# A change to a kernel

A Trainium2 kernel in raw Bass. Each change is traced through the code before it is run; then its result is given, and at the end why.

## The inputs

From the reference program:

~~~python
kernel_name = 'mk_sandwich_d1_jaxref_r4_f94bd4'
~~~

The reference program's inputs, by name, type and shape:

~~~text
L0_attn_hidden_states: float32 [4, 1024, 256]
L0_attn_Wq: float32 [256, 256]
L0_attn_Wk: float32 [256, 256]
L0_attn_Wv: float32 [256, 256]
L0_attn_Wb: float32 [4, 256]
L0_attn_conv_q: float32 [256, 4]
L0_attn_conv_k: float32 [256, 4]
L0_attn_conv_v: float32 [256, 4]
L0_attn_fir_s: float32 [4, 64, 3]
L0_attn_fir_m: float32 [4, 64, 15]
L0_attn_fir_l: float32 [4, 64, 63]
L0_attn_gate_w: float32 [4, 5, 256]
L0_attn_gate_b: float32 [4, 5]
L0_attn_log_temp: float32 [4, 1]
L0_attn_eps_param: float32 [4, 1]
L0_attn_norm_w: float32 [64]
L0_attn_Wo: float32 [256, 256]
L0_ffn_W_r: float32 [256, 256]
L0_ffn_W_k: float32 [256, 256]
L0_ffn_W_v: float32 [256, 256]
L0_ffn_mu_r: float32 [256]
L0_ffn_mu_k: float32 [256]
~~~

## The kernel

This version passes the check below. Parts that the changes do not touch are left out, as marked.

~~~python
from contextlib import ExitStack
import concourse.bass as bass
from concourse import mybir
F32 = mybir.dt.float32
ALU = mybir.AluOpType
ACT = mybir.ActivationFunctionType
AX = mybir.AxisListType.X
P = 128
B, L, D, H = 4, 1024, 256, 4
DK = D // H
C = 64
N = L // C
HALVES = D // P
PAIRS = H // 2
U = PAIRS * B
G4 = B
G5 = G4 + 1
BLK = B * N
TAPS = 4
PAD = TAPS - 1
LP = L + PAD
NG = 6
MS0 = 48
# ... lines 24 to 30 stand in the diff
C_R, C_ID, C_LOW, C_UP, C_NM1, C_HS, C_LV = 0, 64, 192, 256, 320, 384, 386
NCONST = C_LV + C * NL
NSMALL = 3 * HALVES * TAPS + 2 * HALVES + 1 + PAIRS * 5 + 2 * PAIRS
def build(nc, x, out, wgate, consts, smalls, wq, wk, wv, wo, wr, wfk, wfv, fl, fms):
    ctx = ExitStack()
    with ctx:
        def sb(name, shape):
            return ctx.enter_context(nc.sbuf_tensor(name, shape, F32))
        def sem(name):
            return ctx.enter_context(nc.semaphore(name))
        xnT_dram = nc.dram_tensor("xnT_scratch", (P, HALVES, B, LP), F32, kind="Internal").ap()
        v_dram = nc.dram_tensor("v_scratch", (N, P, U, DK), F32, kind="Internal").ap()
        cst = sb("cst", [P, NCONST])
        ident = cst[:, C_ID:C_ID + P]
        rstack = cst[:, C_R:C_R + C]
        low = cst[:, C_LOW:C_LOW + C]
        up = cst[:, C_UP:C_UP + C]
        negpairs = cst[:, C_NM1:C_NM1 + C]
        headsel = cst[:, C_HS:C_HS + 32]
        twice = cst[:, C_R:C_R + P]
        def level_mask(l):
            return cst[:, C_LV + C * l:C_LV + C * (l + 1)]
        w = {k: sb("w_" + k, [P, HALVES, D]) for k in ("q", "k", "v", "o", "r", "fk", "fv")}
        w_gate = sb("w_gate", [P, HALVES, H * NG])
        small = sb("small", [P, NSMALL])
        conv_w = small[:, 0:24].rearrange("p (i h k) -> p i h k", i=3, h=HALVES)
        mu = small[:, 24:28].rearrange("p (i h) -> p i h", i=2)
        norm_w = small[:, 28:29]
        gb = small[:, 29:39].rearrange("p (r g) -> p r g", r=PAIRS)
        inv_temp = small[:, 39:41]
        mix_eps = small[:, 41:43]
        neg_half = sb("neg_half", [P, U])
        powers = sb("powers", [P, 2, U])
        mix_scale = sb("mix_scale", [P, PAIRS])
        gates = sb("gates", [P, NG, PAIRS, BLK])
# ... lines 66 to 76 stand in the diff
                n *= k
            view = whole[:, at[0]:at[0] + n]
            at[0] += n
            if len(shape) == 2:
                return view.rearrange("p (a b) -> p a b", b=shape[1])
            if len(shape) == 3:
                return view.rearrange("p (a b c) -> p a b c", b=shape[1], c=shape[2])
            return view
        M_TILES = L // P
        SA = 2 * M_TILES * D + HALVES * LP + HALVES * (C + L) + N * PAIRS * DK
        seq = sb("seq", [P, SA])
        sa = [0]
        xa = carve(seq, sa, M_TILES, D)
        xna = carve(seq, sa, M_TILES, D)
        xnT = carve(seq, sa, HALVES, LP)
        vT = carve(seq, sa, HALVES, C + L)
        vb = carve(seq, sa, N, PAIRS, DK)
# ... lines 94 to 100 stand in the diff
        rs_a = sb("rs_a", [P, M_TILES])
        cva = sb("cva", [P, 2, 256])
        ac = [0]
        def take(*shape):
            return carve(arena, ac, *shape)
        xwin, v_c, cv, kq, sq = take(HALVES, B, C + PAD), take(U, DK), take(4, B, C), take(U, 2, C), take(2 * U, C)
        Mt, Mc, X2, rest = (take(U, C) for _ in range(4))
        Z, Pm = (take(2 * G5, C) for _ in range(2))
        vp, S, ut, ov, o1, o2, osq, oT = (take(U, DK) for _ in range(8))
        x_in, t1, x1, xn2, th, f2, t3, y_out = (take(2, D) for _ in range(8))
        xf = take(HALVES, B, C + 1)
        dx, xr, xk, rl, ka = (take(HALVES, B * C) for _ in range(5))
        ssel, rk = take(2, U), take(2, U)
        rr, d2, qs, oms, ro = (take(1, U) for _ in range(5))
        ss64 = take(4 * U)[0:C]
        bn, mv, ve, rs = take(3, 2, 6), take(3, 2, 2), take(3, 2), take(3, 2)
        assert ac[0] <= A_V + A_T and sc[0] <= SA
        bank = [ctx.enter_context(nc.psum_tensor(f"bank{i}", [P, 512], F32)) for i in range(8)]
        s = {n: sem(n) for n in (
            "consts_in", "weights_in", "half_set", "pads_set",
            "xa_in", "a_stats", "a_rs", "a_normed", "a_xT", "a_xT_out", "a_xT_stored", "a_proj",
# ... lines 122 to 128 stand in the diff
            "umm", "ut", "state", "omm", "S", "o1", "o2", "osq", "oms", "ro", "obd", "oT_mm", "oT",
            "ymm", "st1", "r1", "t1", "x1", "st2", "r2", "xn2", "xT", "halo", "xf", "dx", "mix",
            "rmm", "kmm", "th", "rl", "ka", "vmm", "f2", "st3", "r3", "t3", "y_out", "stored")}
        block = ctx.enter_context(nc.Block())
        x4 = x.rearrange("b (n t) c -> b n t c", t=C)
        out4 = out.rearrange("b (n t) c -> b n t c", t=C)
        UPPER = [slice(0, 32), slice(64, 96)]
        HH = [slice(0, 64), slice(64, 128)]
        N_W = 7 + 1 + 1
        def alone(eng):
            eng.nop(nofuse=True)
        def grp(g):
            return slice(G4 * g, G4 * g + G4)
        def padded(g):
            return slice(G5 * g, G5 * g + G4)
        def units(ap, k=C):
            return ap.rearrange("p (u k) -> p u k", k=k)
        @block.sync
        def _(sp):
            xam = [x[b].rearrange("(m p) c -> p m c", p=P) for b in range(B)]
            sp.dma_start(xa, xam[0]).then_inc(s["xa_in"], 16)
            sp.dma_start(cst[:, :], consts).then_inc(s["consts_in"], 16)
            for key, src in (("v", wv), ("q", wq), ("k", wk), ("o", wo), ("r", wr), ("fk", wfk), ("fv", wfv)):
# ... lines 152 to 169 stand in the diff
                sp.dma_start(xnT_dram[:, :, b, :], xnT).then_inc(s["a_xT_stored"], 16)
            def v_store(b):
                sp.wait_ge(s["a_vb"], b * 16 + 16)
                alone(sp)
                for pr in range(PAIRS):
                    sp.dma_start(v_dst[:, pr, b], vb[:, :, pr, :]).then_inc(s["a_vb_stored"], 16)
            def sequence(b):
                xT_store(b)
                sp.wait_ge(s["a_normed"], b * 8 + 8)
                alone(sp)
                sp.dma_start(xa, x_flat[:, b + 1]).then_inc(s["xa_in"], 16)
                v_store(b)
            sequence(0)
            with sp.Fori(1, B - 1) as b:
# ... lines 184 to 194 stand in the diff
                for hf in range(HALVES):
                    sp.dma_start(xwin[:, hf], xnT_dram[:, hf, :, bass.ds(n * C, C + PAD)]).then_inc(s["window_in"], 16)
            def values_in(n):
                sp.wait_ge(s["vp"], n * 1)
                alone(sp)
                sp.wait_ge(s["ov"], n * 2)
                alone(sp)
                sp.dma_start(v_c, v_dram[n]).then_inc(s["v_in"], 16)
            def rows_in(n):
                sp.wait_ge(s["x1"], n * 1)
                alone(sp)
                for bb in range(2):
                    for j in range(2):
                        sp.dma_start(x_in[HH[bb], j, :], x4[2 * j + bb, n]).then_inc(s["x_in"], 16)
            def rows_out(n):
                sp.wait_ge(s["y_out"], n * 1 + 1)
                alone(sp)
# ... lines 212 to 218 stand in the diff
            values_in(0)
            rows_in(0)
            window_in(1)
            values_in(1)
            def chunk_step(n):
                window_in(n + 2)
                values_in(n + 2)
                rows_in(n + 1)
                rows_out(n)
            chunk_step(0)
            with sp.Fori(1, N - 2) as n:
                chunk_step(n)
            rows_in(N - 1)
            rows_out(N - 2)
            rows_out(N - 1)
            sp.wait_ge(s["stored"], 64 * N)
        @block.gpsimd
        def _(pool):
            pool.memset(neg_half[:, :], -0.5).then_inc(s["half_set"], 1)
            pool.memset(powers[:, 0], 0.5).then_inc(s["half_set"], 1)
            pool.memset(powers[:, 1], -0.5).then_inc(s["half_set"], 1)
            pool.memset(xnT[:, :, 0:PAD], 0.0).then_inc(s["pads_set"], 1)
            pool.memset(vT[:, :, 0:C], 0.0).then_inc(s["pads_set"], 1)
            pool.memset(arena[:, A_V:A_V + A_T], 0.0).then_inc(s["toep_zero"], 1)
            half8 = neg_half[:, 0:U].rearrange("p (a u) -> p a u", a=1)
            pool.wait_ge(s["half_set"], 3)
            def sequence(b):
                pool.wait_ge(s["a_stats"], b * 3 + 3)
                pool.tensor_tensor(rs_a[:, :], ve_a[:, :], neg_half[:, 0:M_TILES], ALU.pow).then_inc(s["a_rs"], 1)
            sequence(0)
            with pool.Fori(1, B) as b:
                sequence(b)
            pool.wait_ge(s["a_win"], 8 * B)
            pool.wait_ge(s["a_gate"], B)
# ... lines 253 to 270 stand in the diff
            pool.memset(xf, 0.0).then_inc(s["state_zero"], 1)
            pool.memset(Z, 0.0).then_inc(s["pad_zero"], 1)
            pool.memset(Pm, 0.0).then_inc(s["pad_zero"], 1)
            pool.wait_ge(s["state_zero"], 1)
            def row_gate(g, n):
                return gates[:, g, :, :].rearrange("p r (b n) -> p (r b) n", n=N)[:, :, bass.ds(n, 1)]
            def norms(n):
                pool.wait_ge(s["ssel"], n * 2 + 2)
                pool.wait_ge(s["norms"], n * 2)
                pool.wait_ge(s["vp"], n * 1)
                pool.tensor_tensor(rk, ssel, powers[:, :, :], ALU.pow).then_inc(s["norms"], 1)
                pool.wait_ge(s["norms"], n * 2 + 1)
                pool.wait_ge(s["o1"], n * 1)
                pool.tensor_tensor(qs.rearrange("p a (u o) -> p (a u) o", o=1), row_gate(3, n),
                                   rk[:, 1].rearrange("p (u o) -> p u o", o=1), ALU.mult).then_inc(s["norms"], 1)
            def values(n):
# ... lines 287 to 289 left out
                pool.tensor_tensor(vp, v_c, rk[:, 0].rearrange("p (u o) -> p u o", o=1).broadcast_to((P, U, DK)),
                                   ALU.mult).then_inc(s["vp"], 1)
            def direct(n):
                pool.wait_ge(s["v_in"], n * 16 + 16)
                local = fir[:, :, :, :].rearrange("p d r (b n) -> p (r b) d n", n=N)[:, :, :, bass.ds(n, 1)]
                pool.wait_ge(s["o2"], n * 1)
                pool.tensor_tensor(ov, v_c, row_gate(4, n).broadcast_to((P, U, DK)), ALU.mult).then_inc(s["ov"], 1)
                pool.wait_ge(s["ov"], n * 2 + 1)
                ov4 = ov.rearrange("p u (d o) -> p u d o", o=1)
                pool.tensor_tensor(ov4, ov4, local, ALU.add).then_inc(s["ov"], 1)
            def power(n, src_sem, per, dst_sem, dst, src, k):
                pool.wait_ge(s[src_sem], n * per + per)
                pool.tensor_tensor(dst, src, half8 if k == U else neg_half[:, 0:k], ALU.pow).then_inc(s[dst_sem], 1)
# ... lines 303 to 307 left out
            def output(n):
                pool.wait_ge(s["t3"], n * 1 + 1)
                pool.wait_ge(s["stored"], n * 64)
                pool.tensor_tensor(y_out, t3, x1, ALU.add).then_inc(s["y_out"], 1)
# ... lines 312 to 335 left out
        def _(act):
            act.wait_ge(s["weights_in"], 16 * N_W)
            act.wait_ge(s["pads_set"], 2)
            def a_xT_out(b, q):
# ... lines 340 to 344 left out
                act.activation(xnT[:, :, PAD + 256 * q:PAD + 256 * q + 256],
                               bank[q % 2][:, :].rearrange("p (h t) -> p h t", h=HALVES), ACT.Copy).then_inc(s["a_xT_out"], 1)
            def a_tap(b, i):
                act.wait_ge(s["a_proj"], b * 8 + i + 1)
                act.wait_ge(s["a_vT"], b * 8 + (i - 1 if i >= 2 else 0))
                act.activation(cva[:, i % 2, :], bank[2 + i % 2][:, PAD:PAD + 256], ACT.Copy,
# ... lines 351 to 356 left out
            def a_win_out(b, i):
                act.wait_ge(s["a_win"], b * 8 + i + 1)
                act.activation(vwin[:, P * (i % 2):P * (i % 2) + P, bass.ds(b * N + 4 * (i // 2), 4)],
                               bank[4 + i % 2][:, :].rearrange("p (k c) -> p c k", k=4), ACT.Copy).then_inc(s["a_win_out"], 1)
            def a_vb(b, i):
                q, pr = i // 2, i % 2
                act.wait_ge(s["a_vb_stored"], b * 32)
                act.wait_ge(s["a_win"], b * 8 + i + 1)
                for hh in range(2):
                    act.activation(vb[HH[hh], 4 * q:4 * q + 4, pr, :], units(bank[4 + pr][64:128, :], P)[:, :, HH[hh]],
                                   ACT.Copy).then_inc(s["a_vb"], 1)
# ... lines 368 to 373 left out
                    if q < 2:
                        a_xT_out(b, q + 2)
                    a_silu(b, 2 * q)
                    a_silu(b, 2 * q + 1)
                    if q >= 1:
                        for i in (2 * q - 2, 2 * q - 1):
                            a_win_out(b, i)
                            a_vb(b, i)
                for i in (6, 7):
                    a_win_out(b, i)
                    a_vb(b, i)
            sequence(0)
            with act.Fori(1, B) as b:
                sequence(b)
            act.activation(inv_temp[:, :], inv_temp[:, :], ACT.Exp, scale=-1.0).then_inc(s["g_exp"], 1)
            act.wait_ge(s["a_gate_out"], 8 * B)
# ... lines 390 to 397 stand in the diff
                act.activation(cv[:, t], bank[t % 2][:, 0:B * (C + PAD)].rearrange("p (b t) -> p b t", b=B)[:, :, PAD:],
                               ACT.Copy, scale=conv_w[:, 1 - t // 2, t % 2, PAD:PAD + 1]).then_inc(s["tap"], 1)
            def silu(n, t):
                kind, g = t // 2, t % 2
                act.wait_ge(s["conv"], n * 12 + 3 * t + 3)
                act.wait_ge(s["gram"], n * 2)
                if kind == 0:
                    act.wait_ge(s["ktr"], n * 2)
                    act.wait_ge(s["ks_mm"], n * 1)
                else:
                    act.wait_ge(s["omm"], n * 1)
                act.wait_ge(s["square"], n * 4)
                for hh in range(2):
                    act.activation((kT_bd, qT_bd)[kind][HH[hh], grp(g), HH[hh]], cv[HH[hh], t], ACT.Silu).then_inc(s["bd"], 1)
                act.activation(kq[:, grp(g), kind, :], cv[:, t], ACT.Silu).then_inc(s["silu"], 1)
            def square(n, t):
# ... lines 414 to 418 left out
            def blocks(dst, src, g, done):
                for hh in range(2):
                    act.activation(dst[HH[hh], grp(g), HH[hh]], src[HH[hh]], ACT.Copy).then_inc(done, 1)
# ... lines 422 to 429 left out
            def kbd_out(n, g):
                act.wait_ge(s["state"], n * 1)
                act.wait_ge(s["ktr"], n * 2 + g + 1)
                act.activation(k_bd[:, grp(g), :], units(bank[g][:, :], P), ACT.Copy).then_inc(s["kbd"], 1)
            def u_out(n):
                act.wait_ge(s["umm"], n * 1 + 1)
                act.activation(ut, units(bank[4][:, :]), ACT.Copy).then_inc(s["ut"], 1)
            def state_out(n):
                act.wait_ge(s["state"], n * 1 + 1)
                act.wait_ge(s["omm"], n * 1 + 1)
                act.activation(S, units(bank[7][:, :]), ACT.Copy).then_inc(s["S"], 1)
# ... lines 441 to 443 left out
            def oT_out(n):
                act.wait_ge(s["oT_mm"], n * 1 + 1)
                act.activation(oT, units(bank[4][:, :]), ACT.Copy, scale=norm_w[:, 0:1]).then_inc(s["oT"], 1)
            def xf_out(n):
                act.wait_ge(s["xT"], n * 1 + 1)
                act.wait_ge(s["halo"], n * 1 + 1)
                for hf in range(HALVES):
                    act.activation(xf[:, hf, :, 1:], bank[4][:, 256 * hf:256 * hf + 256].rearrange("p (b t) -> p b t", b=B),
                                   ACT.Copy).then_inc(s["xf"], 1)
# ... lines 453 to 522 left out
        def _(dve):
            dve.wait_ge(s["weights_in"], 16 * N_W)
            dve.wait_ge(s["consts_in"], 16)
            def a_row_stats(b):
# ... lines 527 to 537 left out
                nc.vector.tensor_scalar(ve_a[:, :].rearrange("p (m o) -> p m o", o=1), mv_a[:, :, 1:2], EPS, None,
                                        ALU.add).then_inc(s["a_stats"], 1)
            def a_norm(b):
                dve.wait_ge(s["a_rs"], b * 1 + 1)
                dve.wait_ge(s["a_xT"], b * 4)
                for m in range(M_TILES):
                    nc.vector.tensor_scalar(xna[:, m, :], xa[:, m, :], mv_a[:, m, 0:1], rs_a[:, m:m + 1],
                                            ALU.subtract, ALU.mult).then_inc(s["a_normed"], 1)
            def a_conv(b, q):
                for j in range(PAD):
                    for i in range(2):
# ... lines 549 to 552 left out
                        nc.vector.scalar_tensor_tensor(cva[:, i, :], bank[2 + i][:, j:j + 256],
                                                       conv_w[:, 2, i, j:j + 1], cva[:, i, :],
                                                       ALU.mult, ALU.add).then_inc(s["a_conv"], 1)
            def a_gates(b):
                dve.wait_ge(s["a_gate"], b * 1 + 1)
                dst = gates.rearrange("p g r (b m two) -> p b g r m two", b=B, two=2)
                for par in range(2):
                    src = bank[6][HH[par], 0:M_TILES * H * NG].rearrange("p (m h g) -> p h g m", h=H, g=NG)
                    for hh in range(2):
                        for pr in range(PAIRS):
                            nc.vector.tensor_copy(dst[HH[hh], b, :, pr, :, par], src[:, 2 * pr + hh]).then_inc(s["a_gate_out"], 1)
# ... lines 564 to 578 left out
            def then(ins):
                steps[0] += 1
                ins.then_inc(s["g_step"], 1)
                dve.wait_ge(s["g_step"], steps[0])
            mixing = gates[:, 0:5]
            mx4 = gmax[:, :, :].rearrange("p r (w o) -> p o r w", o=1).broadcast_to((P, 5, PAIRS, BLK))
# ... lines 585 to 587 left out
            then(nc.vector.tensor_scalar(mix_scale[:, :], mix_eps[:, :], -5.0, 1.0, ALU.mult, ALU.add))
            for g in range(5):
                for pr in range(PAIRS):
                    last = nc.vector.tensor_scalar(gates[:, g, pr, :], gates[:, g, pr, :], gb[:, pr, g:g + 1],
                                                   inv_temp[:, pr:pr + 1], ALU.add, ALU.mult)
            then(last)
            then(nc.vector.tensor_reduce(gmax[:, :, :], mixing.rearrange("p g r w -> p r w g"), AX, ALU.max))
            then(nc.vector.tensor_tensor(mixing, mixing, mx4, ALU.subtract))
            assert steps[0] == G_SHIFTED
            dve.wait_ge(s["g_exp"], 3)
            then(nc.vector.tensor_reduce(gmax[:, :, :], mixing.rearrange("p g r w -> p r w g"), AX, ALU.add))
            then(nc.vector.reciprocal(gmax[:, :, :], gmax[:, :, :]))
            for pr in range(PAIRS):
                last = nc.vector.tensor_scalar(gmax[:, pr, :], gmax[:, pr, :], mix_scale[:, pr:pr + 1], None, ALU.mult)
            then(last)
            then(nc.vector.tensor_tensor(mixing, mixing, mx4, ALU.mult))
            for pr in range(PAIRS):
                last = nc.vector.tensor_scalar(mixing[:, :, pr, :], mixing[:, :, pr, :], mix_eps[:, pr:pr + 1], None, ALU.add)
            then(last)
# ... lines 607 to 628 stand in the diff
                size = LEVELS[l]
                if size == C // 2:
                    return ap[:, :, size:]
                return ap.rearrange("p u (k two s) -> p u k two s", two=2, s=size)[:, :, :, 1]
            def over(ap, u=G4):
                return ap.rearrange("p (o k) -> p o k", o=1).broadcast_to((ap.shape[0], u, C))
            def per_row(ap, g=None):
                v = ap.rearrange("p a (u o) -> p (a u) o", o=1)
                return v.broadcast_to((P, U, C)) if g is None else v[:, grp(g)].broadcast_to((P, G4, C))
            def conv(n, t):
                ps = bank[t % 2][:, 0:B * (C + PAD)].rearrange("p (b t) -> p b t", b=B)
                for j in range(PAD):
                    if j == 0:
                        dve.wait_ge(s["tap"], n * 4 + t + 1)
                    else:
                        dve.wait_ge(s["conv"], n * 12 + 3 * t + j)
                    nc.vector.scalar_tensor_tensor(cv[:, t], ps[:, :, j:j + C], conv_w[:, 1 - t // 2, t % 2, j:j + 1],
                                                   cv[:, t], ALU.mult, ALU.add).then_inc(s["conv"], 1)
            def sumsq_out(n):
                dve.wait_ge(s["sumsq"], n * 1 + 1)
                dve.wait_ge(s["both_mm"], n * 1)
                nc.vector.tensor_scalar(ss64.rearrange("p (a h) -> p a h", h=2),
                                        bank[1][0:C, :].rearrange("p (a w) -> p a w", w=32)[:, :, 0:2], L2EPS, None, ALU.add).then_inc(s["ss64"], 1)
            def norms_in(n):
# ... lines 653 to 656 left out
                for hh in range(2):
                    nc.vector.tensor_copy(ssel[HH[hh]].rearrange("p a (u o) -> p a u o", o=1),
                                          src[HH[hh], :, :, hh:hh + 1]).then_inc(s["ssel"], 1)
            def k_rate(n):
                dve.wait_ge(s["ssel"], n * 2 + 2)
                nc.vector.reciprocal(rr[:, 0], ssel[:, 0]).then_inc(s["rate"], 1)
                beta = gates[:, 5, :, :].rearrange("p r (b n) -> p (r b) n", n=N)[:, :, bass.ds(n, 1)]
                dve.wait_ge(s["rate"], n * 2 + 1)
                dve.wait_ge(s["zbd"], n * 4)
                nc.vector.tensor_tensor(d2.rearrange("p a (u o) -> p (a u) o", o=1), beta,
                                        rr.rearrange("p a (u o) -> p (a u) o", o=1), ALU.mult).then_inc(s["rate"], 1)
            def m_lower(n, g):
                dve.wait_ge(s["gram"], n * 2 + g + 1)
                dve.wait_ge(s["mc"], n * 2)
                nc.vector.tensor_tensor(Mt[:, grp(g)], units(bank[2 + g][:, :], P)[:, :, 0:C], over(low),
                                        ALU.mult).then_inc(s["mt"], 1)
            def m_scaled(n, g):
# ... lines 674 to 677 left out
                nc.vector.tensor_tensor(Mc[:, grp(g)], Mt[:, grp(g)], per_row(d2, g), ALU.mult).then_inc(s["mc"], 1)
            def x_first(n, g):
# ... lines 680 to 682 left out
                nc.vector.tensor_tensor(X2[:, grp(g)], Mc[:, grp(g)], over(negpairs), ALU.mult).then_inc(s["x2"], 1)
                dve.wait_ge(s["x2"], n * 4 + 2 * g + 1)
                nc.vector.tensor_tensor(X2[:, grp(g)], X2[:, grp(g)], over(rstack), ALU.add).then_inc(s["x2"], 1)
# ... lines 686 to 688 left out
            def at_parts(n, g):
                dve.wait_ge(s["gram"], n * 2 + g + 1)
                dve.wait_ge(s["omm"], n * 1)
                for hh in range(2):
                    nc.vector.tensor_tensor(atT_bd[HH[hh], grp(g), HH[hh]], units(bank[2 + g][HH[hh], :], P)[:, :, C:P],
                                            over(up[HH[hh]]), ALU.mult).then_inc(s["at"], 1)
            def p_masked(n, l, g):
                dve.wait_ge(s["mm1"], n * 2 * NL + 2 * l + g + 1)
                for q in UPPER if l == NL - 1 else (slice(0, P),):
                    last = nc.vector.tensor_tensor(changed(Pm[q, padded(g)], l),
                                                   changed(units(bank[2 + g][q, :], P)[:, :, 0:C], l),
                                                   changed(over(level_mask(l)[q]), l), ALU.mult)
# ... lines 701 to 707 left out
            def x_next(n, l, g):
                dve.wait_ge(s["z"], n * 12 + 2 * (l + 1) + g + 1)
                for hh in range(2):
                    nc.vector.transpose(X_bd[HH[hh], grp(g), HH[hh]], Z[HH[hh], padded(g)]).then_inc(s["xbd"], 1)
            def z_scaled(n, g):
                dve.wait_ge(s["z"], n * 12 + 10 + g + 1)
                dve.wait_ge(s["umm"], n * 1)
                for hh in range(2):
                    nc.vector.tensor_tensor(Z_bd[HH[hh], grp(g), HH[hh]], Z[HH[hh], padded(g)], per_row(d2, g)[HH[hh]],
                                            ALU.mult).then_inc(s["zbd"], 1)
# ... lines 718 to 722 left out
            def o_scaled(n):
# ... lines 724 to 726 left out
                nc.vector.tensor_tensor(o1, units(bank[5][:, :]), per_row(qs), ALU.mult).then_inc(s["o1"], 1)
            def o_summed(n):
# ... lines 729 to 731 left out
                nc.vector.tensor_tensor(o2, o1, ov, ALU.add).then_inc(s["o2"], 1)
            def o_meansq(n):
                dve.wait_ge(s["osq"], n * 1 + 1)
                nc.vector.tensor_reduce(oms[:, 0], osq, AX, ALU.add).then_inc(s["oms"], 1)
                dve.wait_ge(s["oms"], n * 2 + 1)
                nc.vector.tensor_scalar(oms[:, 0], oms[:, 0], 1.0 / DK, EPS, ALU.mult, ALU.add).then_inc(s["oms"], 1)
            def o_normed(n):
                dve.wait_ge(s["ro"], n * 1 + 1)
                for hh in range(2):
                    nc.vector.tensor_tensor(o_bd[HH[hh], :, HH[hh]], o2[HH[hh]], per_row(ro)[HH[hh]], ALU.mult).then_inc(s["obd"], 1)
            def row_stats(n, i, name, src, eps, normed):
# ... lines 743 to 753 left out
                nc.vector.tensor_scalar(ve[:, i].rearrange("p (j o) -> p j o", o=1), mv[:, i, :, 1:2], eps, None,
                                        ALU.add).then_inc(s[name], 1)
            def row_norm(n, i, dst, src, name):
                for j in range(2):
                    last = nc.vector.tensor_scalar(dst[:, j, :], src[:, j, :], mv[:, i, j, 0:1], rs[:, i, j:j + 1],
                                                   ALU.subtract, ALU.mult)
# ... lines 760 to 763 left out
            def residual(n):
# ... lines 765 to 770 left out
                nc.vector.tensor_tensor(x1, t1, x_in, ALU.add).then_inc(s["x1"], 1)
# ... lines 772 to 783 left out
            def mix(n, i, dst):
# ... lines 785 to 787 left out
                for hf in range(HALVES):
                    nc.vector.scalar_tensor_tensor(dst[:, hf].rearrange("p (b t) -> p b t", b=B),
                                                   dx[:, hf].rearrange("p (b t) -> p b t", b=B), mu[:, i, hf:hf + 1],
                                                   xf[:, hf, :, 0:C], ALU.mult, ALU.add).then_inc(s["mix"], 1)
            def ffn_out(n):
# ... lines 793 to 795 left out
                nc.vector.scalar_tensor_tensor(f2, th, 1.0, bank[6][:, :].rearrange("p (j c) -> p j c", j=2),
                                               ALU.add, ALU.mult).then_inc(s["f2"], 1)
# ... lines 798 to 930 left out
        def _(pe):
            mm = nc.tensor.matmul
            pe.wait_ge(s["consts_in"], 16)
            pe.wait_ge(s["weights_in"], 16 * N_W)
            def a_xT(b, q):
                pe.wait_ge(s["a_normed"], b * 8 + 2 * q + 2)
                pe.wait_ge(s["a_xT_out"], b * 4 + (q - 1 if q >= 1 else 0))
                for hf in range(HALVES):
                    for k in range(2):
                        last = nc.tensor.transpose(bank[q % 2][:, 256 * hf + P * k:256 * hf + P * k + P],
                                                   xna[:, 2 * q + k, P * hf:P * hf + P], ident)
                last.then_inc(s["a_xT"], 1)
            def a_proj(b, q):
                pe.wait_ge(s["a_xT_out"], b * 4 + q + 1)
                for oh in range(2):
                    i = 2 * q + oh
                    pe.wait_ge(s["a_conv"], b * 24 + (6 * (q - 1) + 5 + oh if i >= 2 else 0))
                    for kh in range(HALVES):
                        last = mm(bank[2 + oh][:, 0:PAD + 256], w["v"][:, kh, P * oh:P * oh + P],
                                  xnT[:, kh, 256 * q:256 * q + 256 + PAD], start=(kh == 0), stop=(kh == 1))
                    last.then_inc(s["a_proj"], 1)
            def a_win(b, i):
                q, pr = i // 2, i % 2
# ... lines 954 to 956 left out
                for k in range(4):
                    at_ = C * (4 * q + k)
                    last = nc.tensor.transpose(bank[4 + pr][:, P * k:P * k + P], vT[:, pr, at_:at_ + P], ident)
                last.then_inc(s["a_win"], 1)
            def a_gate(b):
                pe.wait_ge(s["a_gate_out"], b * 8)
                for m in range(M_TILES):
                    for kh in range(HALVES):
                        last = mm(bank[6][:, H * NG * m:H * NG * (m + 1)], xnT[:, kh, PAD + P * m:PAD + P * m + P],
# ... lines 966 to 973 left out
                a_win(b, 0)
                a_win(b, 1)
                a_xT(b, 3)
                a_proj(b, 2)
                a_win(b, 2)
                a_win(b, 3)
                a_proj(b, 3)
                a_win(b, 4)
                a_win(b, 5)
                a_gate(b)
                a_win(b, 6)
                a_win(b, 7)
            sequence(0)
            with pe.Fori(1, B) as b:
                sequence(b)
            pe.wait_ge(s["a_win_out"], 8 * B)
# ... lines 990 to 1013 stand in the diff
            def proj(n, kind, g):
                if kind == 0:
                    pe.wait_ge(s["window_in"], n * 32 + 32)
                    pe.wait_ge(s["kbd"], n * 2)
                else:
                    pe.wait_ge(s["conv"], n * 12 + 3 * g + 3)
                for kh in range(HALVES):
                    last = mm(bank[g][:, 0:B * (C + PAD)], w["kq"[kind]][:, kh, P * g:P * g + P],
                              xwin[:, kh], start=(kh == 0), stop=(kh == 1))
                last.then_inc(s["proj"], 1)
            def sumsq(n):
                pe.wait_ge(s["square"], n * 4 + 4)
                pe.wait_ge(s["conv"], n * 12 + 12)
                for a in range(2 * U):
                    last = mm(bank[1][0:C, 32 * a:32 * a + 32], sq[:, a], headsel, start=True, stop=True)
                last.then_inc(s["sumsq"], 1)
            def sums_twice(n):
                pe.wait_ge(s["ss64"], n * 1 + 1)
                mm(bank[1][:, 0:4 * U], twice[0:C, :], ss64, start=True, stop=True).then_inc(s["both_mm"], 1)
            def k_turn(n, g):
# ... lines 1034 to 1036 left out
                for u in range(G4):
                    last = nc.tensor.transpose(bank[g][:, P * u:P * u + P], kT_bd[:, G4 * g + u, :], ident)
                last.then_inc(s["ktr"], 1)
            def gram(n, g):
                pe.wait_ge(s["silu"], n * 4 + 4)
                pe.wait_ge(s["z"], n * 12)
                for u in range(G4):
                    last = mm(bank[2 + g][:, P * u:P * u + P], kT_bd[:, G4 * g + u, :], kq[:, G4 * g + u],
                              start=True, stop=True)
                last.then_inc(s["gram"], 1)
            def mz(n, l, g):
# ... lines 1048 to 1052 left out
                for u in range(G4):
                    if l == NL - 1:
                        for q in UPPER:
                            last = mm(bank[2 + g][q, P * u + 32:P * u + C], M_bd[:, G4 * g + u, q],
                                      Z[:, G5 * g + u, 32:C], start=True, stop=True)
                    else:
                        last = mm(bank[2 + g][:, P * u:P * u + P], M_bd[:, G4 * g + u, :],
                                  Z[:, G5 * g + u:G5 * g + u + 2, :], start=True, stop=True)
                last.then_inc(s["mm1"], 1)
            def zp(n, l, g):
# ... lines 1063 to 1067 left out
                for u in range(G4):
                    if l == NL - 1:
                        for q in UPPER:
                            last = mm(bank[2 + g][q, P * u + 32:P * u + C], X_bd[:, G4 * g + u, q],
                                      Pm[:, G5 * g + u, 32:C], start=True, stop=True)
                    else:
                        last = mm(bank[2 + g][:, P * u:P * u + P], X_bd[:, G4 * g + u, :],
                                  Pm[:, G5 * g + u:G5 * g + u + 2, :], start=True, stop=True)
                last.then_inc(s["mm2"], 1)
            def scan_k(n):
# ... lines 1078 to 1080 left out
                for u in range(U):
                    last = mm(bank[4][:, C * u:C * u + C], kT_bd[:, u, :], S[:, u, :], start=True, stop=True)
                last.then_inc(s["ks_mm"], 1)
            def scan_u(n):
                pe.wait_ge(s["zbd"], n * 4 + 4)
                pe.wait_ge(s["rest"], n * 1 + 1)
                for u in range(U):
                    last = mm(bank[4][:, C * u:C * u + C], Z_bd[:, u, :], rest[:, u, :], start=True, stop=True)
                last.then_inc(s["umm"], 1)
            def scan_state(n):
                pe.wait_ge(s["ut"], n * 1 + 1)
                pe.wait_ge(s["kbd"], n * 2 + 2)
                for u in range(U):
                    last = mm(bank[7][:, C * u:C * u + C], k_bd[:, u, :], ut[:, u, :], start=False, stop=False,
                              skip_group_check=True)
                last.then_inc(s["state"], 1)
            def scan_o(n):
# ... lines 1098 to 1102 left out
                for u in range(U):
                    mm(bank[5][:, C * u:C * u + C], qT_bd[:, u, :], S[:, u, :], start=True, stop=False)
                    last = mm(bank[5][:, C * u:C * u + C], atT_bd[:, u, :], ut[:, u, :], start=False, stop=True)
                last.then_inc(s["omm"], 1)
            def o_turn(n):
                pe.wait_ge(s["obd"], n * 2 + 2)
                for u in range(U):
                    last = mm(bank[4][:, C * u:C * u + C], o_bd[:, u, :], rstack, start=True, stop=True)
                last.then_inc(s["oT_mm"], 1)
            def tokens(lhs, wt, dst, k_first=0):
                for j in range(2):
                    for kh in range(HALVES):
                        last = mm(dst[:, 256 * j:256 * j + 256], lhs[:, kh, P * j:P * j + P], wt[:, kh, :],
                                  start=(kh == 0), stop=(kh == 1))
                return last
            def y_rows(n):
                pe.wait_ge(s["oT"], n * 1 + 1)
                pe.wait_ge(s["o1"], n * 1 + 1)
                tokens(oT.rearrange("p (r b) t -> p r (b t)", r=PAIRS), w["o"], bank[5]).then_inc(s["ymm"], 1)
            def x_turn(n):
                pe.wait_ge(s["xn2"], n * 1 + 1)
                pe.wait_ge(s["oT"], n * 1 + 1)
                for hf in range(HALVES):
                    for j in range(2):
                        last = nc.tensor.transpose(bank[4][:, 256 * hf + P * j:256 * hf + P * j + P],
                                                   xn2[:, j, P * hf:P * hf + P], ident)
                last.then_inc(s["xT"], 1)
            def ffn_k(n):
                pe.wait_ge(s["mix"], n * 4 + 2)
                pe.wait_ge(s["t1"], n * 1 + 1)
                for oh in range(2):
                    for kh in range(HALVES):
                        last = mm(bank[5][:, 256 * oh:256 * oh + 256], w["fk"][:, kh, P * oh:P * oh + P], xk[:, kh, :],
# ... lines 1136 to 1230 left out
def constants():
    import numpy as np
    c = np.zeros((P, NCONST), np.float32)
    i = np.arange(P) % C
    j = np.arange(C)
    c[:, C_ID:C_ID + P] = np.eye(P)
    c[:, C_R:C_R + C] = i[:, None] == j[None, :]
    c[:, C_LOW:C_LOW + C] = i[:, None] > j[None, :]
    c[:, C_UP:C_UP + C] = i[:, None] <= j[None, :]
    c[:, C_NM1:C_NM1 + C] = -1.0 * ((i[:, None] // 2 == j[None, :] // 2) & (i[:, None] > j[None, :]))
    for l, size in enumerate(LEVELS):
        same = i[:, None] // (2 * size) == j[None, :] // (2 * size)
        c[:, C_LV + C * l:C_LV + C * (l + 1)] = same & (i[:, None] // size % 2 == 0) & (j[None, :] // size % 2 == 1)
    c[:, C_HS] = np.arange(P) < C
    c[:, C_HS + 1] = np.arange(P) >= C
    return c
def kernel(**inputs):
    import numpy as np
# ... lines 1249 to 1260 stand in the diff
        "x": g["attn_hidden_states"],
        "wgate": np.concatenate([g["attn_gate_w"], g["attn_Wb"][:, None, :]], axis=1).reshape(H * NG, D).T,
        "consts": constants(),
        "wq": g["attn_Wq"].T, "wk": g["attn_Wk"].T, "wv": g["attn_Wv"].T, "wo": g["attn_Wo"].T,
        "wr": g["ffn_W_r"].T, "wfk": g["ffn_W_k"].T, "wfv": g["ffn_W_v"].T,
        "smalls": np.concatenate([
            *(g[k].reshape(HALVES, P, TAPS).transpose(1, 0, 2).reshape(P, -1) for k in ("attn_conv_q", "attn_conv_k", "attn_conv_v")),
            *(g[k].reshape(HALVES, P).T for k in ("ffn_mu_r", "ffn_mu_k")),
            np.tile(g["attn_norm_w"], 2)[:, None],
            *(per_head(g[k]) for k in ("attn_gate_b", "attn_log_temp", "attn_eps_param"))], axis=1),
        "fl": padded(g["attn_fir_l"]),
        "fms": np.stack([padded(g["attn_fir_m"]), padded(g["attn_fir_s"])]),
    }
    arrays = {k: np.ascontiguousarray(v) for k, v in arrays.items()}
    nc = bacc.Bacc("TRN2", target_bir_lowering=False, num_devices=1)
    a = {k: nc.dram_tensor(k, v.shape, F32, kind="ExternalInput").ap() for k, v in arrays.items()}
    out = nc.dram_tensor("out", (B, L, D), F32, kind="ExternalOutput").ap()
    build(nc, a["x"], out, *(a[k] for k in (
        "wgate", "consts", "smalls", "wq", "wk", "wv", "wo", "wr", "wfk", "wfv", "fl", "fms")))
    r = run_bass_kernel_spmd(nc, [arrays], core_ids=[0])
    return r.results[0]["out"]
~~~

## The check

Each version is built for the chip and then run in the instruction-level simulator with its race detector on. The run must end, and the outputs must be finite and agree with the reference within bounds. A version can fail by a data race, a semaphore race, a deadlock, NaN or inf, wrong values, a read of memory that it has not written, or a refusal by the build. The simulator fills memory that was never written with NaN and refuses most reads of bytes that still belong to an earlier tile.

## Change 1, to the kernel above

~~~diff
--- before.py
+++ after.py
@@ -24,7 +24,11 @@
 ROWS = 2 * P - C
 LEVELS = (2, 4, 8, 16, 32)
 NL = len(LEVELS)
-GC = 64
+GC = 32
+NF = 3
+TILES = D // 4
+PER = GC // 4
+ROW = NF * C
 FG = D // GC
 EPS, L2EPS = 1e-5, 1e-6
 G_SHIFTED, G_STEPS = 5, 11
@@ -66,11 +70,10 @@
         gmax = sb("gmax", [P, PAIRS, BLK])
         fir = sb("fir", [P, DK, PAIRS, BLK])
         A_V = BLK * D
-        A_T = 3 * C * GC
+        A_T = 2 * NF * C * GC
         arena = sb("arena", [P, A_V + A_T])
         vwin = arena[:, 0:A_V].rearrange("p (c w) -> p c w", w=BLK)
-        toep_l = arena[:, A_V:A_V + C * GC].rearrange("p (t c) -> p t c", c=GC)
-        toep_ms = arena[:, A_V + C * GC:A_V + A_T].rearrange("p (f t c) -> p f t c", f=2, c=GC)
+        toep = arena[:, A_V:A_V + A_T].rearrange("p (i f c t) -> p i f c t", i=2, f=NF, c=GC)
         def carve(whole, at, *shape):
             n = 1
             for k in shape:
@@ -94,7 +97,8 @@
         sc = [0]
         kT_bd, qT_bd, k_bd, atT_bd, M_bd, X_bd, Z_bd, o_bd = (carve(seq, sc, U, P) for _ in range(8))
         bd_all = seq[:, 0:sc[0]]
-        fprod = carve(seq, sc, 2, 512)
+        fprod = carve(seq, sc, 3, 2 * ROW)
+        fgate = carve(seq, sc, PAIRS, 2 * ROW)
         stats_a = sb("stats_a", [P, M_TILES, 6])
         mv_a = sb("mv_a", [P, M_TILES, 2])
         ve_a = sb("ve_a", [P, M_TILES])
@@ -122,7 +126,7 @@
             "a_tap", "a_conv", "a_vT", "a_win", "a_win_out", "a_vb", "a_vb_stored", "a_gate",
             "a_gate_out",
             "g_step", "g_exp",
-            "toep_zero", "toep_l_in", "toep_ms_in", "fir_mm", "fir_prod", "fir_sum",
+            "toep_zero", "toep_even_in", "toep_odd_in", "fir_mm", "fir_prod", "fir_turn", "fir_out", "fgate_mm", "fgate",
             "bd_zero", "state_zero", "pad_zero", "window_in", "v_in", "x_in", "proj", "tap", "conv", "silu", "square", "bd",
             "sumsq", "ss64", "both_mm", "ssel", "norms", "rate", "vp", "ov", "ktr", "kbd", "gram", "mt", "mc", "x2", "at",
             "mbd", "xbd0", "z", "mm1", "pm", "mm2", "xbd", "zbd", "ks_mm", "rest",
@@ -152,18 +156,18 @@
                 sp.dma_start(w[key][:, :, :], src.rearrange("(h p) d -> p h d", p=P)).then_inc(s["weights_in"], 16)
             sp.dma_start(w_gate[:, :, :], wgate.rearrange("(h p) d -> p h d", p=P)).then_inc(s["weights_in"], 16)
             sp.dma_start(small[:, :], smalls).then_inc(s["weights_in"], 16)
-            def load_l(g):
-                sp.dma_start(toep_l, runs(fl[g], 0, P)).then_inc(s["toep_l_in"], 16)
-            def load_ms(g):
+            def load(g):
+                landed = s["toep_odd_in" if g % 2 else "toep_even_in"]
+                sp.dma_start(toep[:, g % 2, 0], runs(fl[g], 0, P)).then_inc(landed, 16)
                 for i in range(2):
-                    sp.dma_start(toep_ms[MS0:P, i], runs(fms[i, g], MS0, P - MS0)).then_inc(s["toep_ms_in"], 16)
+                    sp.dma_start(toep[MS0:P, g % 2, 1 + i], runs(fms[i, g], MS0, P - MS0)).then_inc(landed, 16)
             def runs(taps, first, rows):
-                return bass.AP(taps.tensor, taps.offset + (first + C - 1) * GC, [[GC, rows], [-GC, C], [1, GC]])
+                return bass.AP(taps.tensor, taps.offset + P - first, [[-1, rows], [ROWS, GC], [1, C]])
             x_flat = x.rearrange("b (m p) c -> p b m c", p=P)
             v_dst = v_dram.rearrange("n p (r b) d -> p r b n d", b=B)
             sp.wait_ge(s["toep_zero"], 1)
-            load_l(0)
-            load_ms(0)
+            load(0)
+            load(1)
             def xT_store(b):
                 sp.wait_ge(s["a_xT_out"], b * 4 + 4)
                 alone(sp)
@@ -184,11 +188,9 @@
                 sequence(b)
             xT_store(B - 1)
             v_store(B - 1)
-            for g in range(1, FG):
-                sp.wait_ge(s["fir_mm"], g * 12 - 8)
-                load_l(g)
-                sp.wait_ge(s["fir_mm"], g * 12)
-                load_ms(g)
+            for g in range(2, FG):
+                sp.wait_ge(s["fir_mm"], (g - 1) * PER)
+                load(g)
             def window_in(n):
                 sp.wait_ge(s["proj"], n * 4)
                 alone(sp)
@@ -212,7 +214,7 @@
                 for bb in range(2):
                     for j in range(2):
                         sp.dma_start(out4[2 * j + bb, n], y_out[HH[bb], j, :]).then_inc(s["stored"], 16)
-            sp.wait_ge(s["fir_mm"], 12 * FG)
+            sp.wait_ge(s["fir_mm"], TILES)
             sp.wait_ge(s["a_xT_stored"], 16 * B)
             sp.wait_ge(s["a_vb_stored"], 32 * B)
             window_in(0)
@@ -253,18 +255,8 @@
             pool.wait_ge(s["a_xT_stored"], 16 * B)
             pool.wait_ge(s["a_vb_stored"], 32 * B)
             pool.memset(bd_all, 0.0).then_inc(s["bd_zero"], 1)
-            for g in range(FG):
-                for f in range(1, 3):
-                    for j in range(4):
-                        q = 8 * g + 4 * (f - 1) + j
-                        acc = fir[:, 32 * (g % 2) + 8 * j:32 * (g % 2) + 8 * j + 8, g // 2, :]
-                        pool.wait_ge(s["fir_prod"], 12 * g + 4 * f + j + 1)
-                        if f == 2:
-                            pool.wait_ge(s["fir_sum"], q - 3)
-                        pool.tensor_tensor(acc, acc, fprod[:, q % 2, :].rearrange("p (c w) -> p c w", w=BLK),
-                                           ALU.add).then_inc(s["fir_sum"], 1)
-            pool.wait_ge(s["fir_mm"], 12 * FG)
-            pool.wait_ge(s["fir_sum"], 8 * FG)
+            pool.wait_ge(s["fir_mm"], TILES)
+            pool.wait_ge(s["fir_out"], TILES // 4)
             pool.wait_ge(s["g_step"], G_STEPS)
             pool.wait_ge(s["bd_zero"], 1)
             pool.memset(S, 0.0).then_inc(s["S"], 1)
@@ -390,8 +382,15 @@
             act.activation(gates[:, 5], gates[:, 5], ACT.Tanh, scale=0.5).then_inc(s["g_exp"], 1)
             act.wait_ge(s["g_step"], G_SHIFTED)
             act.activation(gates[:, 0:5], gates[:, 0:5], ACT.Exp).then_inc(s["g_exp"], 1)
-            act.wait_ge(s["fir_mm"], 12 * FG)
             act.wait_ge(s["bd_zero"], 1)
+            for pr in range(PAIRS):
+                act.wait_ge(s["fgate_mm"], pr + 1)
+                act.activation(fgate[:, pr, :], bank[6 + pr][:, 0:2 * ROW], ACT.Copy).then_inc(s["fgate"], 1)
+            for m in range(TILES // 4):
+                act.wait_ge(s["fir_turn"], 4 * m + 4)
+                act.activation(fir[:, 8 * (m % 8):8 * (m % 8) + 8, m // 8, :],
+                               bank[4 + m % 2][:, :].rearrange("p (d w) -> p d w", w=BLK), ACT.Copy).then_inc(s["fir_out"], 1)
+            act.wait_ge(s["fir_mm"], TILES)
             def tap(n, t):
                 act.wait_ge(s["proj"], n * 4 + t + 1)
                 act.wait_ge(s["silu"], n * 4)
@@ -607,22 +606,14 @@
             then(nc.vector.tensor_scalar(gates[:, 5], gates[:, 5], 0.5, 0.5, ALU.mult, ALU.add))
             assert steps[0] == G_STEPS
             dve.wait_ge(s["bd_zero"], 1)
-            for g in range(FG):
-                for f in range(3):
-                    wt = gates[:, 2 - f, g // 2, :].rearrange("p (o w) -> p o w", o=1).broadcast_to((P, 8, BLK))
-                    for j in range(4):
-                        k = 12 * g + 4 * f + j
-                        q = 8 * g + 4 * (f - 1) + j
-                        dve.wait_ge(s["fir_mm"], k + 1)
-                        if f == 0:
-                            dst = fir[:, 32 * (g % 2) + 8 * j:32 * (g % 2) + 8 * j + 8, g // 2, :]
-                        else:
-                            dst = fprod[:, q % 2, :].rearrange("p (c w) -> p c w", w=BLK)
-                            if q >= 2:
-                                dve.wait_ge(s["fir_sum"], q - 1)
-                        nc.vector.tensor_tensor(dst, bank[k % 8][:, :].rearrange("p (c w) -> p c w", w=BLK), wt,
-                                                ALU.mult).then_inc(s["fir_prod"], 1)
-            dve.wait_ge(s["fir_mm"], 12 * FG)
+            dve.wait_ge(s["fgate"], PAIRS)
+            for q in range(TILES):
+                dve.wait_ge(s["fir_mm"], q + 1)
+                if q >= 3:
+                    dve.wait_ge(s["fir_turn"], q - 2)
+                nc.vector.tensor_tensor(fprod[:, q % 3, :], bank[q % 4][:, 0:2 * ROW], fgate[:, q // (TILES // 2), :],
+                                        ALU.mult).then_inc(s["fir_prod"], 1)
+            dve.wait_ge(s["fir_mm"], TILES)
             dve.wait_ge(s["bd_zero"], 1)
             dve.wait_ge(s["pad_zero"], 2)
             def changed(ap, l):
@@ -990,24 +981,46 @@
             pe.wait_ge(s["a_gate_out"], 8 * B)
             pe.wait_ge(s["a_conv"], 24 * B)
             pe.wait_ge(s["a_vb"], 16 * B)
-            for g in range(FG):
-                for f in range(3):
-                    if f == 0:
-                        pe.wait_ge(s["toep_l_in"], 16 * (g + 1))
-                    elif f == 1:
-                        pe.wait_ge(s["toep_ms_in"], 32 * (g + 1))
-                    toep = toep_l if f == 0 else toep_ms[:, f - 1]
-                    for j in range(4):
-                        k = 12 * g + 4 * f + j
-                        if k >= 8:
-                            pe.wait_ge(s["fir_prod"], k - 7)
-                        for hh in range(2):
-                            for d in range(8):
-                                c = P * (g // 2) + 64 * hh + 32 * (g % 2) + 8 * j + d
-                                last = mm(bank[k % 8][HH[hh], BLK * d:BLK * d + BLK],
-                                          toep[:, :, 32 * hh + 8 * j + d], vwin[:, c, :], start=True, stop=True)
-                        last.then_inc(s["fir_mm"], 1)
-            pe.wait_ge(s["fir_prod"], 12 * FG)
+            def fir_tile(q):
+                g, pr, dp = q // PER, q // (TILES // 2), q % (TILES // 2)
+                if q % PER == 0:
+                    pe.wait_ge(s["toep_odd_in" if g % 2 else "toep_even_in"], 48 * (g // 2 + 1))
+                if q >= 4:
+                    pe.wait_ge(s["fir_prod"], q - 3)
+                out_ = bank[q % 4][:, 0:2 * ROW].rearrange("p (f w) -> p f w", f=NF)
+                for hh in range(2):
+                    for i in range(2):
+                        d = 2 * dp + i
+                        cin = (GC // 2) * hh + d % (GC // 2)
+                        last = mm(out_[HH[i], :, 64 * hh:64 * hh + C], vwin[:, P * pr + 64 * hh + d, :],
+                                  toep[:, g % 2, :, cin, :], start=True, stop=True)
+                last.then_inc(s["fir_mm"], 1)
+            def fir_turn(q):
+                pe.wait_ge(s["fir_prod"], q + 1)
+                if q % 4 == 0 and q >= 8:
+                    pe.wait_ge(s["fir_out"], q // 4 - 1)
+                tile = fprod[:, q % 3, :].rearrange("p (f w) -> p f w", f=NF)
+                for f in range(NF):
+                    last = mm(bank[4 + q // 4 % 2][:, P * (q % 4):P * (q % 4) + P], tile[:, f, :], ident,
+                              start=(f == 0), stop=(f == NF - 1))
+                last.then_inc(s["fir_turn"], 1)
+            def fir_gates(pr):
+                pe.wait_ge(s["g_step"], G_STEPS)
+                for f in range(NF):
+                    for i in range(2):
+                        last = mm(bank[6 + pr][HH[i], P * f:P * f + P], gates[:, 2 - f, pr, :], ident, start=True, stop=True)
+                last.then_inc(s["fgate_mm"], 1)
+            LAG = 2
+            for q in range(TILES + LAG):
+                if q == 4:
+                    fir_gates(0)
+                    fir_gates(1)
+                if q < TILES:
+                    fir_tile(q)
+                if q >= LAG:
+                    fir_turn(q - LAG)
+            pe.wait_ge(s["fir_prod"], TILES)
+            pe.wait_ge(s["fir_out"], TILES // 4)
             pe.wait_ge(s["state_zero"], 1)
             for hf in range(HALVES):
                 mm(bank[7][:, 256 * hf:256 * hf + 256], ident, xf[:, 0, 0:B, 0:C], start=True, stop=True)
@@ -1249,12 +1262,12 @@
     import concourse.bacc as bacc
     from concourse.bass_utils import run_bass_kernel_spmd
     g = {k[3:]: np.asarray(v) for k, v in inputs.items()}
-    order = np.arange(D).reshape(PAIRS, 2, 2, 32).transpose(0, 2, 1, 3).reshape(D)
+    order = np.arange(D).reshape(PAIRS, 2, 2 * C // GC, GC // 2).transpose(0, 2, 1, 3).reshape(D)
     def padded(f):
         taps = f.reshape(D, -1)[order].T
         rows = np.zeros((ROWS, D), f.dtype)
         rows[P - taps.shape[0]:P] = taps
-        return rows.reshape(ROWS, FG, GC).transpose(1, 0, 2)
+        return rows[::-1].reshape(ROWS, FG, GC).transpose(1, 2, 0)
     def per_head(v):
         return np.repeat(v.reshape(PAIRS, 2, -1).transpose(1, 0, 2).reshape(2, -1), C, axis=0)
     arrays = {
~~~

### Trace

1. Hunks, in order.
 - Constants: GC 64→32, so FG=8; NF=3, TILES=64, PER=8, ROW=192.
 - Arena: A_T=2·NF·C·GC; one double-slot `toep` replaces `toep_l`/`toep_ms`.
 - `fprod` becomes 3×384; `fgate` 2×384 is new, in `seq`.
 - Semaphores: `toep_even_in`, `toep_odd_in`, `fir_turn`, `fir_out`, `fgate_mm`, `fgate` come; `toep_l_in`, `toep_ms_in`, `fir_sum` go.
 - SP: `load(g)` with a reversed tap AP; refills at `(g - 1) * PER`.
 - Pool: FIR sums removed; waits on `fir_mm` TILES and `fir_out` 16.
 - ACT: copies banks 6, 7 to `fgate`, and banks 4, 5 to `fir`.
 - DVE: products of banks 0..3 with `fgate` into `fprod`.
 - PE: `fir_tile`, `fir_turn`, `fir_gates`, driven by one loop with LAG=2.
 - Host: `order` in blocks of 16 channels; taps reversed and transposed.

2. Space. A_T was 3·64·64=12288 and is 2·3·64·32=12288. In `seq`, the block-diagonals take 8·8·128=8192; adding 1152+768 gives 10112. SA is 4096+2054+2176+2048=10374 words. 10374−10112=262 words, 1048 bytes spare, so `assert ... sc[0] <= SA` holds. The three extra semaphores stay within the 256 on the core, of which some are reserved, going by the printed names.

3. Do the taps still line up? `taps.offset + P - first` with steps [-1, 192, 1] reads reversed row 128−first−p+t. For first=0 this spans 1..191, inside ROWS=192; for first=48, p up to 79, it spans 1..143. Reversed row 128−P'+t is old row 63+P'−t, the row the old AP read. The last dim is contiguous. `order` gives [pr, block, hh, 16], so group g=4·pr+d//16 and column 16·hh+d%16, which is `cin`. Alignment is kept.

4. Slot refill. Three DMAs of 16 make 48 per load. PE waits 48·(g//2+1) on the parity's semaphore. `load(2)` waits `fir_mm` 8, that is, tiles 0..7 have completed, all of group 0; `load(7)` waits 48, the end of group 5. A later load on one semaphore is issued only after PE passed the earlier count, so increments of different loads are not mixed. Rows 0..47 of filters 1 and 2 keep the zeros of the `toep_zero` memset, which covers both slots.

5. Operands. In `fir_tile`, the stationary `vwin[:, c, :]` is [128,64], the moving operand [128,3,64], the output [64,3,64] at partition 0 or 64, inside 384 of 512 columns. `fir_turn` multiplies a [128,128] slice by `ident`, accumulating three filters, with start only at f=0; no other matmul enters that bank between the three. Output partitions are (hh,t), columns (i,w), and ACT stores eight d per m at `8 * (m % 8)`, which agrees with d=2·dp+i. The gate matmul turns `gates[:, 2 - f, pr, :]` into [64,128], the same gate per filter as before. Nothing is seen there for the build to refuse.

6. Bank and buffer reuse. `fir_tile(4)` waits `fir_prod` 1, so bank 0 has been read. DVE product 3 waits `fir_turn` 1, so `fprod` slot 0 is free; product 63 waits 61, for turn 60. `fir_turn(8)` waits `fir_out` 1 before reusing bank 4; `fir_turn(60)`, m=15, waits 14. Each count names the right predecessor.

7. Former users. Before its loop PE waits `a_win_out`, `a_gate_out`, `a_conv` and `a_vb`, covering banks 2..6. The `fgate` range 9344..10112 overlays `vb`; ACT waits `bd_zero`, which Pool raises after `a_vb_stored` 32·B. No race appears. With the `fir_sum` waits removed, Pool's later stages instead depend on `fir_out`.

8. Startup of the PE loop, by hand. What feeds the first product? DVE runs `dve.wait_ge(s["fgate"], PAIRS)` before its whole loop, so product 0 needs `fgate`=2. ACT increments `fgate` only after `act.wait_ge(s["fgate_mm"], pr + 1)`. `fgate_mm` is raised only in `fir_gates`.
 - q=0: `fir_tile(0)`; q < 2, no turn.
 - q=1: `fir_tile(1)`; no turn.
 - q=2: `fir_tile(2)`, then `if q >= LAG: fir_turn(q - LAG)` issues `fir_turn(0)`, whose first line is `pe.wait_ge(s["fir_prod"], q + 1)`, that is `fir_prod` ≥ 1.
 - q=4 would issue `fir_gates(0)` and `fir_gates(1)`.

9. Can `fir_prod` reach 1 otherwise? The printed increments of `fir_prod` are only the DVE products, all behind the `fgate` wait. Can PE pass the wait at q=2? The Trainium skill's TensorE page allows only weight loads to be pulled ahead; matmuls stay in program order, and the gate matmuls lie two iterations behind a wait in PE's own stream. So PE waits for DVE, DVE for ACT, ACT for PE: `fir_prod`=0, `fgate`=0, `fgate_mm`=0, for ever. `fir_mm` stands at 3, so SP also stops at `load(2)`, which wants 8.

10. Does the gate side come ready on its own? `g_step` reaches 11 from DVE and ACT alone, with ACT's exponentials ahead of the gate copies. That does not help, because it only readies the gate inputs; PE never reaches the matmuls that use them.

11. Weighing. Tap layout, channel order, slots, banks and space close. The circular wait at q=2 is certain on every schedule and precedes any FIR output. The expected end is a hang in the FIR phase: the gate transposes are placed at q=4 while the first turn, at q=LAG=2, already needs them.

Verdict before the run: it deadlocks (chance of passing: 3 in 100).

### Result

The version was refused by the build.

~~~text
ValueError: I-64: neuron-cc cannot compile the DMA traced at kernel.py:161. Its source access pattern on fl is [[-1, 128], [192, 32], [1, 64]] ([step, count] in elements, after Bass reshaped it to match the other side), starting at element 128. Dim 0 has a step of -1, and only a later dim may step backwards through DRAM. Issue one DMA for each step of dim 0, or copy in forward order and reorder afterwards (a matmul with a flipped identity reverses the partitions of finite values).
  line 1293, in kernel: r = run_bass_kernel_spmd(nc, [arrays], core_ids=[0])
~~~

## Trying a fix

The build refuses the DMA at kernel.py:161, `load`'s read of `fl`: source [[-1, 128], [192, 32], [1, 64]] from element 128. For `first` = 0, `runs` gives exactly that; the change reversed the taps and walked partitions by -1. The two `fms` loads share the slip with 80 rows. Partition p and time t need old row 63+p-t, so one of p and t must fall in any compact layout. A repair must supply a forward partition step with contiguous t. Laying the windows out in `padded` as (FG, P, GC, C) does so for all three filters and leaves `toep` and the matmuls alone. Trace steps 8 and 9 also hold: `fir_gates` must precede `fir_turn(0)`, so `q == 4` becomes `q == LAG`.

~~~diff
--- before.py
+++ after.py
@@ -163,5 +163,5 @@
                     sp.dma_start(toep[MS0:P, g % 2, 1 + i], runs(fms[i, g], MS0, P - MS0)).then_inc(landed, 16)
             def runs(taps, first, rows):
-                return bass.AP(taps.tensor, taps.offset + P - first, [[-1, rows], [ROWS, GC], [1, C]])
+                return taps[first:first + rows]
             x_flat = x.rearrange("b (m p) c -> p b m c", p=P)
             v_dst = v_dram.rearrange("n p (r b) d -> p r b n d", b=B)
@@ -1013,5 +1013,5 @@
             LAG = 2
             for q in range(TILES + LAG):
-                if q == 4:
+                if q == LAG:
                     fir_gates(0)
                     fir_gates(1)
@@ -1268,5 +1268,6 @@
         rows = np.zeros((ROWS, D), f.dtype)
         rows[P - taps.shape[0]:P] = taps
-        return rows[::-1].reshape(ROWS, FG, GC).transpose(1, 2, 0)
+        at = C - 1 + np.arange(P)[:, None] - np.arange(C)[None, :]
+        return rows[at].reshape(P, C, FG, GC).transpose(2, 0, 3, 1)
     def per_head(v):
         return np.repeat(v.reshape(PAIRS, 2, -1).transpose(1, 0, 2).reshape(2, -1), C, axis=0)
~~~

Every source is now a forward slice, 2048 contiguous elements per partition, and the indices 0..190 stay inside ROWS=192. Slots, counts and on-chip space do not change; the filter inputs grow to 8·128·32·64 elements per filter in DRAM. At q=2 the gate matmuls come before the first wait on `fir_prod`, in banks 6 and 7, whose printed users are done. What remains is a later refusal or race in the new FIR code that the build error hid. Chance of passing: 84 in 100.

The patched version passed the check.

The run confirms that the patched version builds and passes; it was not run on a chip. The patch cures both faults, but no run tested either hunk alone. It gives up the compact taps: the host now expands each filter from 49,152 to 2,097,152 elements. "A repair must supply a forward partition step with contiguous t" is too strong: the message asks only for a forward dim 0, and it leaves a backward step on t open.

## Why change 1 failed

The rule comes from the message: in this DMA's DRAM source, dim 0 may not step backwards, and only a later dim may. Before the change the rule was kept by `[[GC, rows], [-GC, C], [1, GC]]`, whose dim 0 steps forward and whose backward step is in dim 1.

The second fault has its own rule: a matmul that another engine's progress depends on has to be issued before the wait on that progress in PE's own stream. Before the change there was no `fir_gates`: the FIR products read `gates` directly, and the matmuls that feed `gates` were issued before the FIR loop.

On a chip. The build refuses this version, so no program exists and nothing reaches a chip.

The trace in hindsight. Step 3 is true in what it states but stopped short. It wrote out the "steps [-1, 192, 1]", checked that the taps align and that the last dim is contiguous, and passed over the sign of dim 0. Step 5 looked for a build refusal in the matmuls and in ACT's store, not in the DMAs, so no step asked whether the new DMA source may be traced. The diff's removed line was the hint: its backward step was in dim 1, while the new line moves one into dim 0. That contrast marks the DMA as something to check; the rule itself is in the message.

The cycle of steps 8 and 9 does follow from the printed lines, but it was not run, since the build refused first. The patched version does not have it: `if q == LAG:` issues both gate turns before `fir_turn(0)`. The forecast of a hang in step 11, and the verdict that repeats it, were false, because a build refusal precedes any hang.

To carry over. When a change rewrites a hand-built DMA access pattern on DRAM, check the sign of the step in dim 0 as well as the values it fetches: the build here refuses a backward dim 0, while by its message a later dim may step backwards.
